# A change to a kernel

A Trainium2 kernel in raw Bass. Each change is traced through the code before it is run; then its result is given, and at the end why.

## The inputs

From the reference program:

~~~python
kernel_name = 'mk_prb_d2_jaxref_r8_d898b8'
~~~

The reference program's inputs, by name, type and shape:

~~~text
L0_attn_x: float32 [4, 512, 256]
L0_attn_w_q: float32 [256, 256]
L0_attn_w_k: float32 [256, 64]
L0_attn_w_v: float32 [256, 64]
L0_attn_w_o: float32 [256, 256]
L0_attn_attn_norm_w: float32 [256]
L0_attn_moe_norm_w: float32 [256]
L0_attn_gate_w: float32 [256, 8]
L0_attn_w1: float32 [8, 256, 128]
L0_attn_w3: float32 [8, 256, 128]
L0_attn_w2: float32 [8, 128, 256]
L0_ffn_W1: float32 [7, 256, 256]
L0_ffn_Wg: float32 [7, 256, 256]
L0_ffn_W2: float32 [7, 256, 256]
L0_ffn_Ws1: float32 [256, 256]
L0_ffn_Wsg: float32 [256, 256]
L0_ffn_Ws2: float32 [256, 256]
L0_ffn_gate_w: float32 [256, 7]
L0_ffn_gate_b: float32 [7]
L0_ffn_biases: float32 [7]
L1_attn_w_qkv: float32 [768, 256]
L1_attn_w_proj: float32 [256, 256]
L1_attn_b_proj: float32 [256]
L1_ffn_W_fc: float32 [1024, 256]
L1_ffn_W_proj: float32 [256, 1024]
~~~

## The kernel

This version passes the check below. Parts that the changes do not touch are left out, as marked.

~~~python
import concourse.bass as bass
from concourse import mybir
from contextlib import ExitStack
F32 = mybir.dt.float32
FR = mybir.dt.float32r
BF16 = mybir.dt.bfloat16
ALU = mybir.AluOpType
ACT = mybir.ActivationFunctionType
AX = mybir.AxisListType
P = 128
B, L, D = 4, 512, 256
NT = L // P
T = B * NT
DK = D // P
HQ, HKV, HD = 16, 4, 16
REP = HQ // HKV
QK = (HQ + HKV) * HD
QKV = QK + HKV * HD
EPS = 1e-5
BIG = -1e30
NE = 8
GW = 8 * (2 * B - 1)
HF, HM = 256, 128
H2, D2 = 8, 32
HID = 1024
HB = HID // P
GROUP = 64
NG = HID * D // P // GROUP
FEPS = 2.0 ** -23
TERN_EDGE = 257 / 512
PARTS = 6
ROWS = PARTS * HD
NEGP = 3
AUG = ROWS + NEGP
class Ring:
    def __init__(self, depth, uses):
        self.depth, self.total = depth, len(uses)
        self.index, self.by, self.count = {}, [], {"act": 0, "dve": 0}
        for r, (name, who) in enumerate(uses):
            self.index[name] = r
            self.count[who] += 1
            self.by.append((who, self.count[who]))
        assert self.total % depth == 0
    def full(self, b, name):
        return self.total * (b + 1) + self.index[name] + 1
SHARE = (4, 2, 1, 1)
P1 = [(g, t, range(j, j + SHARE[t])) for g in range(HKV) for t in range(NT) for j in range(0, REP, SHARE[t])]
P2 = [(g, kb, range(j, j + SHARE[3 - kb])) for g in range(HKV) for kb in range(NT)
      for j in range(0, REP, SHARE[3 - kb])]
P2_LAST = [max(n for n, (g, kb, _) in enumerate(P2) if NT * g + kb == s) for s in range(HQ)]
QT_DVE = (1, 3, 5)
ACT_TILES = 2
AV_LAG = 2
RING1 = Ring(3, [(("qkv", t), "act") for t in range(NT)]
             + [(("kt", g), "dve") for g in range(HKV)]
             + [(("qt", i), "dve" if i in QT_DVE else "act") for i in range(HQ // 2)]
             + [(("p1", n), "dve") for n in range(len(P1))]
             + [(("nt", i), "dve") for i in range(NT // 2)]
             + [(("p2", n), "act") for n in range(len(P2))]
# ... lines 60 to 69 left out
                 if s[0] in ("kv", "q", "vk", "h", "o1", "ot", "pr")])
KEEP = 3
SLOTS = 50
PLACES = dict(w1=0, w2=32, start=1, qkv=1, rope=4, split0=5, split1=3, qt=(2, 5, 7), p1=(1, 3, 5, 7, 9),
              p0=0, negm=2, nt=2, av=1, ot=1, ao=2, wo=1)
def layer1_body():
    slot = [0]
    body = []
    def experts(n):
        for _ in range(n):
            if slot[0] < SLOTS:
                body.append(("x", slot[0]))
                slot[0] += 1
    experts(PLACES["start"])
    body += [("qkv", t) for t in range(NT)]
    experts(PLACES["qkv"])
    body.append(("rope", 0))
    experts(PLACES["rope"])
    body.append(("split", 0))
    experts(PLACES["split0"])
    body.append(("split", 1))
    experts(PLACES["split1"])
    for g in range(HKV):
        body.append(("kt", g))
    for i in range(HQ // 2):
        body.append(("qt", i))
        if i in PLACES["qt"]:
            experts(1)
    experts(PLACES["p0"])
    for n in range(len(P1)):
        body.append(("p1", n))
        for j, at in ((1, PLACES["w1"]), (2, PLACES["w2"])):
            if n == at:
                body.append(("w", j))
            if n in (at + 2, at + 5, at + 8):
                body.append(("wl", 3 * j + (n - at - 2) // 3))
        if n % 11 in PLACES["p1"]:
            experts(1)
    body.append(("negm", 0))
    experts(PLACES["negm"])
    body += [("nt", i) for i in range(NT // 2)]
    experts(PLACES["nt"])
    for n in range(len(P2)):
        body.append(("p2", n))
        if n in P2_LAST[AV_LAG:]:
            body.append(("av", P2_LAST.index(n) - AV_LAG))
    experts(PLACES["av"])
    body += [("av", s) for s in range(HQ - AV_LAG, HQ)]
    experts(PLACES["ot"])
    for t in range(NT):
        body.append(("ot", t))
    experts(PLACES["ao"])
    body += [("ao", k) for k in range(DK)]
    experts(PLACES["wo"])
    body += [("wo", t) for t in range(NT // 2)]
    experts(SLOTS)
    body += [("norm", 0)]
    return body
BODY1 = layer1_body()
def build(nc, x, cs, mask, ident, tri, w_qkv, w_o, anw, mnw, gate_f, gate_m, gate_b, bias_f,
          w_ffn, w_moe, w_qkv2, b_proj2, w_tern, out):
    ctx, att, first, late, raws, exp, acts = (ExitStack() for _ in range(7))
    def mem(name, shape, dt=F32, where=ctx):
        return where.enter_context(nc.sbuf_tensor(name, shape, dt))
    def sem(name):
        return ctx.enter_context(nc.semaphore(name))
    with ctx:
# ... lines 137 to 140 left out
        idf = mem("idf", [P, P])
        idb = mem("idb", [P, P], BF16)
# ... lines 143 to 176 left out
        qkv = mem("qkv", [P, NT, QK], F32, att)
        rq = mem("rq", [P, NT, QK], F32, att)
        rt = [mem(f"rt{i}", [P, NT, QK // 2], F32, att) for i in range(2)]
        ks = mem("ks", [P, NT, HKV, PARTS, HD], BF16, att)
        vaug = mem("vaug", [P, NT, HKV, 32], F32, att)
        kT = mem("kT", [P, HKV, L], BF16, att)
        qT = mem("qT", [P, HQ, L], BF16, att)
# ... lines 184 to 189 left out
        ve2 = mem("ve2", [P, NT], F32, att)
        r2 = mem("r2", [P, NT], F32, att)
        union = mem("union", [P, 2 * REP * L], F32, first)
        qs = union[:, 0:NT * PARTS * D // 2].bitcast(BF16).rearrange("p (t h s c) -> p t h s c", t=NT, h=HQ, s=PARTS)
        q_rot = rq[:, :, 0:D].rearrange("p t (h c) -> p t h c", c=HD)
        k_rot = rq[:, :, D:QK].rearrange("p t (h c) -> p t h c", c=HD)
        def q_tile(t):
            return rq[:, t, 0:D].rearrange("p (h o c) -> p h o c", o=1, c=HD).to_broadcast([P, HQ, 3, HD])
        PT = [v.rearrange("p (j q) -> p j q", j=REP) for v in
              (union[:, 0:4 * REP * P], union[:, 4 * REP * P:7 * REP * P],
               qkv[:, :, :].rearrange("p t c -> p (t c)")[:, 0:2 * REP * P], union[:, 7 * REP * P:8 * REP * P])]
# ... lines 201 to 246 left out
        PS = [ctx.enter_context(nc.psum_tensor(f"PS{i}", [P, 512], F32)) for i in range(8)]
        OACC = PS[3]
        YB, SUMS = PS[5:7], PS[7]
# ... lines 250 to 257 left out
        pool_set, pool_body1 = sem("pool_set"), sem("pool_body1")
        a_full = [sem("a_full1"), sem("a_full2")]
        a_free = [{w: sem(f"a_free_{w}{i}") for w in ("act", "dve")} for i in (1, 2)]
        rope_re, rope_im, split_h, split_r, split_m, split_l = map(
            sem, ["rope_re", "rope_im", "split_h", "split_r", "split_m", "split_l"])
        neg_in, negm_ready, sel_done, av_done, o_out, ao_hi = map(
            sem, ["neg_in", "negm_ready", "sel_done", "av_done", "o_out", "ao_hi"])
        ssq_ready, ve2_ready, r2_ready, hm_ready = map(sem, ["ssq_ready", "ve2_ready", "r2_ready", "hm_ready"])
        XS = [{n: sem(f"expert_{n}_{i}") for n in ("raw_in", "split", "g_full", "u_full", "silu", "t_done",
# ... lines 267 to 274 left out
        held = [sem("held_act"), sem("held_pool")]
# ... lines 276 to 278 left out
        def flat(t):
            return t[:, :, :].rearrange("p k c -> p (k c)")
        tb2, traw2 = (v[:, :, :, :].rearrange("p a g c -> p (a g) c") for v in (tb, traw))
        tabs2, tsc2, tth2 = (v[:, :, :].rearrange("p a g -> p (a g)") for v in (tabs, tscb, tth))
        def rope_views(i):
            def pairs(v):
                return v.rearrange("p t (h c two) -> p t h c two", c=HD // 2, two=2)
            src, dst = pairs(qkv[:, :, :]), pairs(rq[:, :, :])
            shape = [P, NT, HQ + HKV, HD // 2]
            cos, sin = (cs_s[:, c, :, :].rearrange("p t (o c) -> p t o c", o=1).to_broadcast(shape) for c in (0, 1))
            tmp = rt[i][:, :, :].rearrange("p t (h c) -> p t h c", c=HD // 2)
            return src[:, :, :, :, 0], src[:, :, :, :, 1], cos, sin, dst[:, :, :, :, i], tmp
        O_CREDIT = 4
        class Chain:
            def __init__(self, eng, semaphore, base=0):
                self.eng, self.sem, self.base, self.n = eng, semaphore, base, 0
            def __call__(self, instruction):
                instruction.then_inc(self.sem, 1)
                self.n += 1
                self.eng.wait_ge(self.sem, self.base + self.n)
        def hold(eng, counted):
            eng.sem_inc(counted, 1)
        def ring_done(ring, i, b, r):
            who, n = ring.by[r]
            return a_free[i][who], ring.count[who] * b + n + ring.count[who]
        def wait_full(eng, ring, i, b, name):
            eng.wait_ge(a_full[i], ring.full(b, name))
            return PS[ring.index[name] % ring.depth]
        def wait_done(eng, ring, i, b, name):
            eng.wait_ge(*ring_done(ring, i, b, ring.index[name]))
        def take_bank(eng, ring, i, b, name):
            r = ring.index[name]
            if r >= ring.depth:
                eng.wait_ge(*ring_done(ring, i, b, r - ring.depth))
            else:
                who, n = ring.by[ring.total - ring.depth + r]
                eng.wait_ge(a_free[i][who], ring.count[who] * b + n)
            return PS[r % ring.depth]
        def emptied(ins, ring, i, name):
            who, _ = ring.by[ring.index[name]]
            ins.then_inc(a_free[i][who], 1)
        def three(eng, psum, pairs, first=True, last=True):
            n = 0
            for (ah, al, bh, bl) in pairs:
                for lhs, rhs in ((ah, bh), (ah, bl), (al, bh)):
                    ins = eng.matmul(psum, lhs, rhs, start=first and n == 0, stop=last and n == 3 * len(pairs) - 1)
                    n += 1
            return ins
        BANKS = [dict(g=[PS[4]], u=[PS[5]], o=[[PS[6], PS[7]]]),
                 dict(g=[PS[0], PS[1]], u=[PS[2], PS[3]], o=[[PS[4], PS[5]], [PS[6], PS[7]]])]
        BLOCKS = [HF // P, HM // P]
        HALVES = [8 * BLOCKS[0], 8 * BLOCKS[1]]
        def w_view(i, q, which):
            W = (Wh, Wl)[which][q]
            if i == 0:
                v = W[:, :].rearrange("p (m k c) -> p m k c", m=3, k=2)
                return v[:, 0], v[:, 1], v[:, 2]
            v = W[:, 0:4 * HM].rearrange("p (k m c) -> p m k c", m=2, k=2)
            return v[:, 0], v[:, 1], W[:, 4 * HM:4 * HM + D].rearrange("p (k c) -> p k c", k=1)
        def pe_up(eng, i, b, n, m, gate):
# ... lines 339 to 341 left out
            if gate and m == 0 and c == 0:
                eng.wait_ge(s["split"], 2 * b + q + 1)
            eng.wait_ge(s["silu" if gate else "t_done"], HALVES[i] * b + h + 1)
            bank = banks[h % len(banks)]
            j = 0 if gate else 1
# ... lines 347 to 366 left out
        def act_silu(eng, i, b, h):
            s = XS[i]
            eng.wait_ge(s["g_full"], HALVES[i] * b + h + 1)
            eng.wait_ge(s["lo_done"], HALVES[i] * b + h + 1)
            g = BANKS[i]["g"]
            eng.activation(hid_t[h % 2][:, :], g[h % len(g)][:, :], ACT.Silu).then_inc(s["silu"], 1)
        def act_hi(eng, i, b, h):
            s, n, m = XS[i], h // BLOCKS[i], h % BLOCKS[i]
            eng.wait_ge(s["t_done"], HALVES[i] * b + h + 1 + len(BANKS[i]["u"]))
            eng.wait_ge(s["o_full"], 16 * b + 2 * n - 2 + O_CREDIT)
            eng.activation(hid_h[n % 2][m][:, :], hid_t[h % 2][:, :], ACT.Copy).then_inc(s["hi_done"], 1)
        def dve_product(eng, i, b, h):
            s = XS[i]
            eng.wait_ge(s["u_full"], HALVES[i] * b + h + 1)
            eng.wait_ge(s["silu"], HALVES[i] * b + h + 1 + len(BANKS[i]["g"]))
            u = BANKS[i]["u"]
            eng.tensor_tensor(hid_t[h % 2][:, :], hid_t[h % 2][:, :], u[h % len(u)][:, :], ALU.mult)\
               .then_inc(s["t_done"], 1)
        def pool_lo(eng, i, b, h):
            s, n, m = XS[i], h // BLOCKS[i], h % BLOCKS[i]
            eng.wait_ge(s["hi_done"], HALVES[i] * b + h + 1)
            eng.tensor_tensor(hid_l[n % 2][m][:, :], hid_t[h % 2][:, :], hid_h[n % 2][m][:, :].bitcast(F32),
                              ALU.subtract).then_inc(s["lo_done"], 1)
        def dve_add(eng, i, b, n, part):
            s, q, c = XS[i], n // 4, n % 4
            eng.wait_ge(s["o_full"], 16 * b + 2 * n + part + 1 + O_CREDIT)
            eng.wait_ge(s["acc_done"], 16 * b + 2 * n + part + 1)
            bank = BANKS[i]["o"][n % len(BANKS[i]["o"])][part]
            for ti in range(2):
                t = NT * c + 2 * part + ti
                w = comb[i][:, t, 2 * b + q:2 * b + q + 1] if isinstance(b, int) else \
                    comb[i][:, t, bass.ds(2 * b + q, 1)]
                ins = eng.scalar_tensor_tensor(out=acc[:, t, :], in0=bank[:, ti * D:(ti + 1) * D], scalar=w,
                                               in1=acc[:, t, :], op0=ALU.mult, op1=ALU.add)
            ins.then_inc(s["acc_done"], 1)
        def expert_step(i, k, who, eng, b, last=False):
# ... lines 403 to 441 left out
        STATS = (22, 25, 28)
        MOE_FIRST, MOE_STEPS = range(-8, 0), 4 * 8
        def bodies(eng):
            with eng.Fori(0, B - 1) as b:
                yield b, False
            yield B - 1, True
# ... lines 448 to 460 left out
        def dve_normalise(eng, f, b):
            eng.wait_ge(rstd_ready, (0, None, B + 1)[f] + b + 1)
            for t in range(NT * b, NT * b + NT):
                ins = eng.tensor_scalar(xn[:, t, :], acc[:, t, :], mv[:, t, 0:1], rstd[:, t:t + 1],
                                        ALU.subtract, ALU.mult)
            ins.then_inc(norm_ready, 1)
        def front_bank(b, k):
            return PS[(DK * b + k) % 6]
# ... lines 469 to 490 left out
        def pe_logits(eng, f, b):
            eng.wait_ge(tr_done, 2 * B * f + DK * (b + 1))
            if b == 0:
                eng.wait_ge(gates_set, 1)
            n, place = 0, slice(8 * (B - 1 - b), 8 * (2 * B - 1 - b))
            for k in range(DK):
                tok = slice(b * L, (b + 1) * L)
                for g, xt in ((gh, xTh), (gl, xTh), (gh, xTl)):
                    ins = eng.matmul(PS[7][0:8 * B, :], g[f][:, k, place], xt[:, k, tok],
                                     start=b == 0 and n == 0, stop=b == B - 1 and n == 5)
                    n += 1
            ins.then_inc(lt_full, 1)
        def pe_logits_back(eng, f):
            eng.wait_ge(lt_out, f + 1)
            for t in range(NT):
                ins = eng.transpose(PS[6][:, t * 8 * B:(t + 1) * 8 * B], lgT[f][:, t * P:(t + 1) * P],
                                    idf[0:8 * B, 0:8 * B])
            ins.then_inc(log_full, 1)
        def act_front(eng, f):
            for b in range(B):
                for k in range(DK):
                    eng.wait_ge(tr_full, 2 * B * f + 2 * b + k + 1)
                    scale = mnw_s[:, k:k + 1] if f == 1 else 1.0
                    eng.activation(xTh[:, k, b * L:(b + 1) * L], front_bank(b, k)[:, :], ACT.Copy,
                                   scale=scale).then_inc(tr_hi, 1)
        def act_route(eng, f):
            eng.wait_ge(log_out, f + 1)
            eng.activation(gexp[:, :, 0:7 + f], glog[:, :, 0:7 + f], ACT.Exp).then_inc(exp_ready, 1)
        def act_logits(eng, f):
            eng.wait_ge(lt_full, B * (f + 1))
            eng.activation(lgT[f], PS[7][0:8 * B, :], ACT.Copy).then_inc(lt_out, 1)
        def dve_front_split(eng, f):
            for b in range(B):
                for k in range(DK):
                    eng.wait_ge(tr_hi, 2 * B * f + 2 * b + k + 1)
                    low, bank = xTl[:, k, b * L:(b + 1) * L], front_bank(b, k)[:, :]
                    high = xTh[:, k, b * L:(b + 1) * L].bitcast(F32)
                    if f == 1:
                        ins = eng.scalar_tensor_tensor(out=low, in0=bank, scalar=mnw_s[:, k:k + 1], in1=high,
                                                       op0=ALU.mult, op1=ALU.subtract)
                    else:
                        ins = eng.tensor_tensor(low, bank, high, ALU.subtract)
                    ins.then_inc(tr_done, 1)
# ... lines 534 to 573 left out
        def split_weights(who, eng, i, b, j, piece=None):
# ... lines 575 to 586 left out
        def load_expert(sp, i, b, j):
            s, n = XS[i], (6 * HF, 4 * HM + D)[i]
            if j > 0:
                sp.wait_ge(s["split"], 2 * b + j)
            src = (w_ffn, w_moe)[i]
            row = src[2 * b + j] if isinstance(b, int) else src[bass.ds(2 * b + j, 1)].rearrange("o p c -> p (o c)")
            sp.dma_start(wraw[:, 0:n], row).then_inc(s["raw_in"], 16)
        @block.sync
        def _(sp):
# ... lines 596 to 598 left out
            load_expert(sp, 0, 0, 0)
            def load_columns(parts, b, loaded):
                for part, own in zip((xTh, xTl), parts):
                    cols = slice(b * L, (b + 1) * L) if isinstance(b, int) else bass.ds(b * L, L)
                    sp.dma_start(own[:, :, :].bitcast(F32), part[:, :, :].bitcast(F32)[:, :, cols])\
                        .then_inc(loaded, 16)
            def place_negm(b):
                wait_done(sp, RING1, 0, b, ("nt", NT // 2 - 1))
                for part in range(NEGP):
                    sp.dma_start(qT[ROWS + part:ROWS + part + 1, :, :], negT[part * HQ:(part + 1) * HQ, :])\
                        .then_inc(neg_in, 16)
# ... lines 610 to 612 left out
            with sp.Fori(0, B - 1) as b:
                load_expert(sp, 0, b, 1)
                sp.wait_ge(a_full[0], RING1.full(b, ("qkv", NT - 1)))
                load_columns((xc_h, xc_l), b + 1, xc_in)
                load_expert(sp, 0, b, 2)
                place_negm(b)
            load_expert(sp, 0, B - 1, 1)
            load_expert(sp, 0, B - 1, 2)
            place_negm(B - 1)
            sp.wait_ge(XS[0]["split"], NE + 1)
            load_expert(sp, 1, 0, 0)
            sp.wait_ge(hm_ready, B)
# ... lines 625 to 627 left out
            for b, last in bodies(sp):
                load_expert(sp, 1, b, 1)
                if not last:
                    load_expert(sp, 1, b, 2)
            sp.wait_ge(XS[1]["split"], NE)
            sp.wait_ge(tr_done, 4 * B + DK)
            load_columns((xd_h, xd_l), 0, xd_in)
            sp.wait_ge(tr_done, 6 * B)
            with sp.Fori(0, B - 1) as b:
                sp.wait_ge(a_full[1], RING2.full(b, ("h", HB - 1)))
                load_columns((xd_h, xd_l), b + 1, xd_in)
            sp.wait_ge(stored, 16 * B)
        @block.scalar
        def _(act):
# ... lines 642 to 671 left out
            with act.Fori(0, B) as b:
                for name, k in BODY1:
# ... lines 674 to 682 left out
                        emptied(act.activation(vaug[:, k, :, 0:HD],
                                               bank[:, QK:QKV].rearrange("p (g c) -> p g c", c=HD),
                                               ACT.Copy, scale=factor), RING1, 0, (name, k))
                    elif (name, k) == ("split", 0):
                        act.wait_ge(rope_re, b + 1)
                        act.wait_ge(rope_im, b + 1)
                        for t in range(ACT_TILES):
                            act.activation(qs[:, t, :, 0:3, :], q_tile(t), ACT.Copy)
                        for slot in (0, 3, 5):
                            ins = act.activation(ks[:, :, :, slot, :], k_rot, ACT.Copy)
                        ins.then_inc(split_h, 1)
                    elif (name, k) == ("split", 1):
                        act.wait_ge(split_r, b + 1)
                        act.activation(qs[:, :, :, 3, :], q_rot, ACT.Copy)
                        act.activation(ks[:, :, :, 1, :], k_rot, ACT.Copy).then_inc(split_m, 1)
                    elif name == "qt" and k not in QT_DVE:
                        bank = wait_full(act, RING1, 0, b, (name, k))
                        emptied(act.activation(qT[0:ROWS, 2 * k:2 * k + 2, :],
                                               bank[0:ROWS, :].bitcast(BF16).rearrange("p (h l) -> p h l", h=2),
                                               ACT.Copy), RING1, 0, (name, k))
                    elif name == "p2":
                        g, kb, heads = P2[k]
                        s, w = NT * g + kb, L - kb * P
                        bank = wait_full(act, RING1, 0, b, (name, k))
                        if g > 0 and heads[0] == 0:
                            act.wait_ge(av_done, HQ * b + s - 3)
                        emptied(act.activation(PT[kb][:, heads[0]:heads[-1] + 1, :],
                                               bank[:, 0:len(heads) * w].rearrange("p (j q) -> p j q", q=w),
                                               ACT.Exp, scale=HD ** -0.5), RING1, 0, (name, k))
                    elif name == "ao":
                        bank = wait_full(act, RING1, 0, b, (name, k))
                        act.activation(aoT_h[:, k, :], bank[:, :], ACT.Copy).then_inc(ao_hi, 1)
                    elif name == "wo":
                        wait_done(act, RING1, 0, b, (name, k))
# ... lines 717 to 778 left out
        def _(pool):
# ... lines 780 to 784 left out
            def pool_rstd(before, b):
                mine = slice(NT * b, NT * b + NT)
                pool.wait_ge(var_ready, before + b + 1)
                pool.tensor_tensor(rstd[:, mine], var_e[:, mine], halves[:, 0:NT], ALU.pow).then_inc(rstd_ready, 1)
# ... lines 789 to 803 left out
            pool.tensor_tensor(wa_l[:, :, :], wa_raw, wa_h[:, :, :].bitcast(F32), ALU.subtract)
            pool.tensor_tensor(wo_l[:, :, :], wo_raw, wo_h[:, :, :].bitcast(F32), ALU.subtract).then_inc(weights_set, 1)
            with pool.Fori(0, B) as b:
                for name, k in BODY1:
# ... lines 808 to 811 left out
                    elif name == "rope":
                        wait_done(pool, RING1, 0, b, ("qkv", NT - 1))
                        even, odd, cos, sin, dst, tmp = rope_views(1)
                        pool.tensor_tensor(dst, even, sin, ALU.mult)
                        pool.tensor_tensor(tmp, odd, cos, ALU.mult).then_inc(pool_body1, 1)
                        pool.wait_ge(pool_body1, b + 1)
                        pool.tensor_tensor(dst, dst, tmp, ALU.add).then_inc(rope_im, 1)
                    elif name == "av":
                        kb = k % NT
                        pool.wait_ge(*ring_done(RING1, 0, b, RING1.index[("p2", P2_LAST[k])]))
                        hold(pool, held[1])
                        diag = PT[kb][:, :, 0:P]
# ... lines 824 to 880 left out
        def _(dve):
# ... lines 882 to 897 left out
            link(dve.tensor_tensor(small[:, :], small[:, :], rstd[:, :], ALU.mult))
            dve.tensor_scalar(var_e[:, :], small[:, :], EPS, None, ALU.add).then_inc(var_ready, 1)
            dve_front_split(dve, 0)
            dve_route(dve, 0, link)
            with dve.Fori(0, B) as b:
                chain = Chain(dve, dve_body1, CHAIN1 * b)
                for name, k in BODY1:
                    if name == "x":
                        expert_step(0, k, "dve", dve, b)
                    elif name == "rope":
                        wait_done(dve, RING1, 0, b, ("qkv", NT - 1))
                        even, odd, cos, sin, dst, tmp = rope_views(0)
                        dve.tensor_tensor(dst, even, cos, ALU.mult)
                        chain(dve.tensor_tensor(tmp, odd, sin, ALU.mult))
                        dve.tensor_tensor(dst, dst, tmp, ALU.subtract).then_inc(rope_re, 1)
                    elif (name, k) == ("split", 0):
                        dve.wait_ge(rope_re, b + 1)
                        dve.wait_ge(rope_im, b + 1)
                        for t in range(ACT_TILES, NT):
                            ins = dve.tensor_copy(qs[:, t, :, 0:3, :], q_tile(t))
                        chain(ins)
                        dve.wait_ge(split_h, b + 1)
                        dve.tensor_tensor(q_rot, q_rot, qs[:, :, :, 0, :], ALU.subtract)
                        dve.tensor_tensor(k_rot, k_rot, ks[:, :, :, 0, :], ALU.subtract)\
                           .then_inc(split_r, 1)
                    elif (name, k) == ("split", 1):
                        dve.wait_ge(split_r, b + 1)
                        dve.tensor_copy(qs[:, :, :, 4, :], q_rot)
                        dve.tensor_copy(ks[:, :, :, 4, :], k_rot)
                        dve.wait_ge(split_m, b + 1)
                        dve.tensor_tensor(qs[:, :, :, 5, :], q_rot, qs[:, :, :, 3, :], ALU.subtract)
                        dve.tensor_tensor(ks[:, :, :, 2, :], k_rot, ks[:, :, :, 1, :], ALU.subtract)\
                           .then_inc(split_l, 1)
                    elif name == "kt":
                        bank = wait_full(dve, RING1, 0, b, (name, k))
                        emptied(dve.tensor_copy(kT[0:ROWS, k, :], bank[0:ROWS, 0:L // 2].bitcast(BF16)),
                                RING1, 0, (name, k))
                    elif name == "qt" and k in QT_DVE:
                        bank = wait_full(dve, RING1, 0, b, (name, k))
                        emptied(dve.tensor_copy(qT[0:ROWS, 2 * k:2 * k + 2, :],
                                                bank[0:ROWS, :].bitcast(BF16).rearrange("p (h l) -> p h l", h=2)),
                                RING1, 0, (name, k))
                    elif name == "nt":
                        bank = wait_full(dve, RING1, 0, b, (name, k))
                        emptied(dve.tensor_copy(negT[:, 2 * k * P:2 * (k + 1) * P],
# ... lines 943 to 950 left out
                    elif name == "negm":
                        wait_done(dve, RING1, 0, b, ("p1", len(P1) - 1))
                        chain(dve.tensor_scalar(mx[:, :, :], mx[:, :, :], -1.0, None, ALU.mult))
                        for part in range(2):
# ... lines 955 to 1003 left out
                    def groups(v):
                        return v[:, gs].rearrange("p (g o) -> p g o", o=1).to_broadcast([P, 16, GROUP])
# ... lines 1006 to 1078 left out
        def _(pe):
# ... lines 1080 to 1089 left out
            with pe.Fori(0, B) as b:
                for name, k in BODY1:
                    if name == "x":
                        expert_step(0, k, "pe", pe, b)
                    elif name == "qkv":
# ... lines 1095 to 1097 left out
                        tok = slice(k * P, k * P + P)
                        three(pe, bank[:, 0:QKV], [(xc_h[:, c, tok], xc_l[:, c, tok], wa_h[:, c, :], wa_l[:, c, :])
                                                   for c in range(DK)]).then_inc(a_full[0], 1)
                    elif name == "kt":
                        if k == 0:
                            pe.wait_ge(split_l, b + 1)
                        bank = take_bank(pe, RING1, 0, b, (name, k))
                        for t in range(NT):
                            ins = pe.transpose(bank[0:ROWS, t * P // 2:(t + 1) * P // 2].bitcast(BF16),
                                               ks[:, t, k, :, :].rearrange("p s c -> p (s c)"), idb[:, :])
                        ins.then_inc(a_full[0], 1)
                    elif name == "qt":
                        bank = take_bank(pe, RING1, 0, b, (name, k))
                        for j in range(2):
                            for t in range(NT):
                                n = (j * NT + t) * P // 2
                                h = 2 * k + j
                                ins = pe.transpose(bank[0:ROWS, n:n + P // 2].bitcast(BF16),
                                                   qs[:, t, h, 0:PARTS, :].rearrange("p s c -> p (s c)"), idb[:, :])
                        ins.then_inc(a_full[0], 1)
                    elif name == "p1":
                        g, t, heads = P1[k]
                        if k == 0:
                            wait_done(pe, RING1, 0, b, ("kt", HKV - 1))
                            wait_done(pe, RING1, 0, b, ("qt", HQ // 2 - 1))
                            wait_done(pe, RING1, 0, b, ("qt", HQ // 2 - 2))
                        bank = take_bank(pe, RING1, 0, b, (name, k))
                        for n, j in enumerate(heads):
                            c = n * (t + 1) * P
                            pe.matmul(bank[:, c + t * P:c + (t + 1) * P], idb[:, :], mask_s[:, :], start=True,
                                      stop=False, skip_group_check=True)
                            ins = pe.matmul(bank[:, c:c + (t + 1) * P], qT[0:ROWS, REP * g + j, t * P:(t + 1) * P],
                                            kT[0:ROWS, g, 0:(t + 1) * P], start=False, stop=True,
                                            skip_group_check=True)
                        ins.then_inc(a_full[0], 1)
                    elif name == "nt":
                        if k == 0:
                            pe.wait_ge(negm_ready, b + 1)
                        bank = take_bank(pe, RING1, 0, b, (name, k))
                        for j in range(2):
                            ins = pe.transpose(bank[0:PARTS * HQ, j * P // 2:(j + 1) * P // 2].bitcast(BF16),
                                               negp[:, 2 * k + j, :, :].rearrange("p s h -> p (s h)"), idb[:, :])
                        ins.then_inc(a_full[0], 1)
                    elif name == "p2":
                        g, kb, heads = P2[k]
# ... lines 1143 to 1281 left out
                            ins = pe.matmul(SUMS[:, t:t + 1], h2sum[:, t * P:(t + 1) * P], ones[:, :],
                                            start=True, stop=True)
                        ins.then_inc(sums_full, 1)
CHAIN1, CHAIN2, CHAIN3 = 12, 8, 6
def kernel(**inputs):
    import numpy as np
    import concourse.bacc as bacc
    from concourse.bass_utils import run_bass_kernel_spmd as run
    a = {n[3:] if n.startswith("L0_") else n: np.asarray(v) for n, v in inputs.items()}
    def rows(w):
        return np.ascontiguousarray(w.reshape(-1, P, w.shape[-1]).transpose(1, 0, 2))
    def experts(per_expert):
        e = [np.concatenate([m.reshape(P, -1) for m in ms], 1) for ms in per_expert]
        return np.ascontiguousarray(np.stack(e + e[:1]))
    inv = (np.float32(1.0) / np.float32(10000.0) ** (np.arange(HD // 2, dtype=np.float32) / np.float32(HD // 2)))
    ang = np.arange(L, dtype=np.float32)[:, None] * inv.astype(np.float32)[None, :]
    cs = np.stack([np.cos(ang), np.sin(ang)]).astype(np.float32).reshape(2, NT, P, HD // 2).transpose(2, 0, 1, 3)
    low = np.arange(P)[:, None] >= np.arange(P)[None, :]
    tri = np.broadcast_to(np.arange(8)[None, :] < np.arange(8)[:, None], (P, 8, 8))
    def pad(v, n, before=0):
        return np.pad(v, [(0, 0)] * (v.ndim - 1) + [(before, n - before - v.shape[-1])])
    ffn = [(rows(w1), rows(wg), rows(w2)) for w1, wg, w2 in
           list(zip(a["ffn_W1"], a["ffn_Wg"], a["ffn_W2"])) + [(a["ffn_Ws1"], a["ffn_Wsg"], a["ffn_Ws2"])]]
    moe = [(w1[:P], w3[:P], w1[P:], w3[P:], w2) for w1, w3, w2 in zip(a["attn_w1"], a["attn_w3"], a["attn_w2"])]
    w_fc = a["L1_ffn_W_fc"].reshape(HB, P, D).transpose(1, 0, 2).reshape(P, -1)
    w_pr = a["L1_ffn_W_proj"].reshape(DK, P, HID).transpose(1, 0, 2).reshape(P, -1)
    arrays = {
        "x": a["attn_x"], "cs": cs, "mask": np.where(low, 0.0, BIG).astype(np.float32),
        "ident": np.eye(P, dtype=np.float32), "tri": tri.astype(np.float32),
        "w_qkv": rows(np.concatenate([a["attn_w_q"], a["attn_w_k"], a["attn_w_v"]], 1)),
        "w_o": rows(a["attn_w_o"]),
        "anw": a["attn_attn_norm_w"].reshape(DK, P).T, "mnw": a["attn_moe_norm_w"].reshape(DK, P).T,
        "gate_f": rows(pad(a["ffn_gate_w"], GW, 8 * (B - 1))), "gate_m": rows(pad(a["attn_gate_w"], GW, 8 * (B - 1))),
        "gate_b": pad(a["ffn_gate_b"], 8), "bias_f": pad(a["ffn_biases"], 8),
        "w_ffn": experts(ffn), "w_moe": experts(moe),
        "w_qkv2": rows(np.concatenate([a["L1_attn_w_qkv"].T, a["L1_attn_w_proj"].T], 1)).reshape(P, -1),
        "b_proj2": a["L1_attn_b_proj"], "w_tern": np.concatenate([w_fc, w_pr], 1),
    }
    nc = bacc.Bacc("TRN2", target_bir_lowering=False, num_devices=1)
    feeds, args = {}, {}
    for name, v in arrays.items():
        feeds[name + "_dram"] = v = np.ascontiguousarray(v)
        args[name] = nc.dram_tensor(name + "_dram", v.shape, mybir.dt.from_np(v.dtype), kind="ExternalInput").ap()
    out = nc.dram_tensor("out_dram", (B, L, D), F32, kind="ExternalOutput").ap()
    build(nc, out=out, **args)
    return run(nc, [feeds], core_ids=[0]).results[0]["out_dram"]
~~~

## The check

Each version is built for the chip and then run in the instruction-level simulator with its race detector on. The run must end, and the outputs must be finite and agree with the reference within bounds. A version can fail by a data race, a semaphore race, a deadlock, NaN or inf, wrong values, a read of memory that it has not written, or a refusal by the build. The simulator fills memory that was never written with NaN and refuses most reads of bytes that still belong to an earlier tile.

## Change 1, to the kernel above

~~~diff
--- before.py
+++ after.py
@@ -30,6 +30,7 @@
 TERN_EDGE = 257 / 512
 PARTS = 6
 ROWS = PARTS * HD
+Q_PARTS, K_PARTS = (0, 0, 0, 1, 1, 2), (0, 1, 2, 0, 1, 0)
 NEGP = 3
 AUG = ROWS + NEGP
 class Ring:
@@ -48,12 +49,10 @@
 P2 = [(g, kb, range(j, j + SHARE[3 - kb])) for g in range(HKV) for kb in range(NT)
       for j in range(0, REP, SHARE[3 - kb])]
 P2_LAST = [max(n for n, (g, kb, _) in enumerate(P2) if NT * g + kb == s) for s in range(HQ)]
-QT_DVE = (1, 3, 5)
-ACT_TILES = 2
+ROT = (2, 0, 1)
 AV_LAG = 2
 RING1 = Ring(3, [(("qkv", t), "act") for t in range(NT)]
-             + [(("kt", g), "dve") for g in range(HKV)]
-             + [(("qt", i), "dve" if i in QT_DVE else "act") for i in range(HQ // 2)]
+             + [(("rot", i), "dve") for i in ROT]
              + [(("p1", n), "dve") for n in range(len(P1))]
              + [(("nt", i), "dve") for i in range(NT // 2)]
              + [(("p2", n), "act") for n in range(len(P2))]
@@ -70,7 +69,7 @@
                  if s[0] in ("kv", "q", "vk", "h", "o1", "ot", "pr")])
 KEEP = 3
 SLOTS = 50
-PLACES = dict(w1=0, w2=32, start=1, qkv=1, rope=4, split0=5, split1=3, qt=(2, 5, 7), p1=(1, 3, 5, 7, 9),
+PLACES = dict(w1=0, w2=32, start=1, qkv=1, rope=4, rot=10, p1=(1, 3, 5, 7, 9),
               p0=0, negm=2, nt=2, av=1, ot=1, ao=2, wo=1)
 def layer1_body():
     slot = [0]
@@ -85,16 +84,9 @@
     experts(PLACES["qkv"])
     body.append(("rope", 0))
     experts(PLACES["rope"])
-    body.append(("split", 0))
-    experts(PLACES["split0"])
-    body.append(("split", 1))
-    experts(PLACES["split1"])
-    for g in range(HKV):
-        body.append(("kt", g))
-    for i in range(HQ // 2):
-        body.append(("qt", i))
-        if i in PLACES["qt"]:
-            experts(1)
+    body += [("rot", i) for i in ROT]
+    body += [("mid", i) for i in ROT]
+    experts(PLACES["rot"])
     experts(PLACES["p0"])
     for n in range(len(P1)):
         body.append(("p1", n))
@@ -177,7 +169,6 @@
         qkv = mem("qkv", [P, NT, QK], F32, att)
         rq = mem("rq", [P, NT, QK], F32, att)
         rt = [mem(f"rt{i}", [P, NT, QK // 2], F32, att) for i in range(2)]
-        ks = mem("ks", [P, NT, HKV, PARTS, HD], BF16, att)
         vaug = mem("vaug", [P, NT, HKV, 32], F32, att)
         kT = mem("kT", [P, HKV, L], BF16, att)
         qT = mem("qT", [P, HQ, L], BF16, att)
@@ -190,11 +181,15 @@
         ve2 = mem("ve2", [P, NT], F32, att)
         r2 = mem("r2", [P, NT], F32, att)
         union = mem("union", [P, 2 * REP * L], F32, first)
-        qs = union[:, 0:NT * PARTS * D // 2].bitcast(BF16).rearrange("p (t h s c) -> p t h s c", t=NT, h=HQ, s=PARTS)
-        q_rot = rq[:, :, 0:D].rearrange("p t (h c) -> p t h c", c=HD)
-        k_rot = rq[:, :, D:QK].rearrange("p t (h c) -> p t h c", c=HD)
-        def q_tile(t):
-            return rq[:, t, 0:D].rearrange("p (h o c) -> p h o c", o=1, c=HD).to_broadcast([P, HQ, 3, HD])
+        parts = [union[:, s * 3 * L // 2:(s + 1) * 3 * L // 2].bitcast(BF16).rearrange("p (i l) -> p i l", i=3)
+                 for s in range(3)]
+        rest = union[:, 9 * L // 2:9 * L // 2 + 3 * L].rearrange("p (i l) -> p i l", i=3)
+        def rot_rows(i):
+            return P if i < 2 else HKV * HD
+        def rot_in(t, i):
+            if i == 2:
+                return rq[:, t, D:QK].rearrange("p (h c) -> p c h", c=HD)
+            return rq[:, t, 0:D].rearrange("p (h i c) -> p i c h", i=2, c=HD)[:, i]
         PT = [v.rearrange("p (j q) -> p j q", j=REP) for v in
               (union[:, 0:4 * REP * P], union[:, 4 * REP * P:7 * REP * P],
                qkv[:, :, :].rearrange("p t c -> p (t c)")[:, 0:2 * REP * P], union[:, 7 * REP * P:8 * REP * P])]
@@ -258,8 +253,8 @@
         pool_set, pool_body1 = sem("pool_set"), sem("pool_body1")
         a_full = [sem("a_full1"), sem("a_full2")]
         a_free = [{w: sem(f"a_free_{w}{i}") for w in ("act", "dve")} for i in (1, 2)]
-        rope_re, rope_im, split_h, split_r, split_m, split_l = map(
-            sem, ["rope_re", "rope_im", "split_h", "split_r", "split_m", "split_l"])
+        rope_re, rope_im, split_h, split_m, split_l, qk_in = map(
+            sem, ["rope_re", "rope_im", "split_h", "split_m", "split_l", "qk_in"])
         neg_in, negm_ready, sel_done, av_done, o_out, ao_hi = map(
             sem, ["neg_in", "negm_ready", "sel_done", "av_done", "o_out", "ao_hi"])
         ssq_ready, ve2_ready, r2_ready, hm_ready = map(sem, ["ssq_ready", "ve2_ready", "r2_ready", "hm_ready"])
@@ -328,6 +323,11 @@
                  dict(g=[PS[0], PS[1]], u=[PS[2], PS[3]], o=[[PS[4], PS[5]], [PS[6], PS[7]]])]
         BLOCKS = [HF // P, HM // P]
         HALVES = [8 * BLOCKS[0], 8 * BLOCKS[1]]
+        def place_k(eng, s):
+            eng.dma_start(kT[s * HD:(s + 1) * HD, :, :], parts[K_PARTS[s]][0:HKV * HD, 2, :]).then_inc(qk_in, 16)
+        def place_q(eng, s):
+            eng.dma_start(qT[s * HD:(s + 1) * HD, :, :].rearrange("c (h i) l -> c h i l", i=2),
+                          parts[Q_PARTS[s]][:, 0:2, :]).then_inc(qk_in, 16)
         def w_view(i, q, which):
             W = (Wh, Wl)[which][q]
             if i == 0:
@@ -602,6 +602,18 @@
                     cols = slice(b * L, (b + 1) * L) if isinstance(b, int) else bass.ds(b * L, L)
                     sp.dma_start(own[:, :, :].bitcast(F32), part[:, :, :].bitcast(F32)[:, :, cols])\
                         .then_inc(loaded, 16)
+            def place_high(b):
+                sp.wait_ge(split_h, 3 * b + 3)
+                for s in range(PARTS):
+                    if K_PARTS[s] == 0:
+                        place_k(sp, s)
+                for s in range(PARTS):
+                    if Q_PARTS[s] == 0:
+                        place_q(sp, s)
+            def place_low(b):
+                sp.wait_ge(split_l, 3 * b + 3)
+                place_k(sp, 2)
+                place_q(sp, 5)
             def place_negm(b):
                 wait_done(sp, RING1, 0, b, ("nt", NT // 2 - 1))
                 for part in range(NEGP):
@@ -614,9 +626,13 @@
                 load_expert(sp, 0, b, 1)
                 sp.wait_ge(a_full[0], RING1.full(b, ("qkv", NT - 1)))
                 load_columns((xc_h, xc_l), b + 1, xc_in)
+                place_high(b)
+                place_low(b)
                 load_expert(sp, 0, b, 2)
                 place_negm(b)
             load_expert(sp, 0, B - 1, 1)
+            place_high(B - 1)
+            place_low(B - 1)
             load_expert(sp, 0, B - 1, 2)
             place_negm(B - 1)
             sp.wait_ge(XS[0]["split"], NE + 1)
@@ -683,23 +699,21 @@
                         emptied(act.activation(vaug[:, k, :, 0:HD],
                                                bank[:, QK:QKV].rearrange("p (g c) -> p g c", c=HD),
                                                ACT.Copy, scale=factor), RING1, 0, (name, k))
-                    elif (name, k) == ("split", 0):
-                        act.wait_ge(rope_re, b + 1)
-                        act.wait_ge(rope_im, b + 1)
-                        for t in range(ACT_TILES):
-                            act.activation(qs[:, t, :, 0:3, :], q_tile(t), ACT.Copy)
-                        for slot in (0, 3, 5):
-                            ins = act.activation(ks[:, :, :, slot, :], k_rot, ACT.Copy)
-                        ins.then_inc(split_h, 1)
-                    elif (name, k) == ("split", 1):
-                        act.wait_ge(split_r, b + 1)
-                        act.activation(qs[:, :, :, 3, :], q_rot, ACT.Copy)
-                        act.activation(ks[:, :, :, 1, :], k_rot, ACT.Copy).then_inc(split_m, 1)
-                    elif name == "qt" and k not in QT_DVE:
-                        bank = wait_full(act, RING1, 0, b, (name, k))
-                        emptied(act.activation(qT[0:ROWS, 2 * k:2 * k + 2, :],
-                                               bank[0:ROWS, :].bitcast(BF16).rearrange("p (h l) -> p h l", h=2),
-                                               ACT.Copy), RING1, 0, (name, k))
+                    elif name == "rot":
+                        bank, n = wait_full(act, RING1, 0, b, (name, k)), rot_rows(k)
+                        act.activation(parts[0][0:n, k, :], bank[0:n, :], ACT.Copy).then_inc(split_h, 1)
+                    elif name == "mid":
+                        n = rot_rows(k)
+                        wait_done(act, RING1, 0, b, ("rot", k))
+                        act.activation(parts[1][0:n, k, :], rest[0:n, k, :], ACT.Copy).then_inc(split_m, 1)
+                        if k == ROT[-1]:
+                            act.wait_ge(split_m, 3 * b + 3)
+                            hold(act, held[0])
+                            for s in range(PARTS):
+                                if K_PARTS[s] == 1:
+                                    place_k(act, s)
+                                if Q_PARTS[s] == 1:
+                                    place_q(act, s)
                     elif name == "p2":
                         g, kb, heads = P2[k]
                         s, w = NT * g + kb, L - kb * P
@@ -910,33 +924,16 @@
                         dve.tensor_tensor(dst, even, cos, ALU.mult)
                         chain(dve.tensor_tensor(tmp, odd, sin, ALU.mult))
                         dve.tensor_tensor(dst, dst, tmp, ALU.subtract).then_inc(rope_re, 1)
-                    elif (name, k) == ("split", 0):
-                        dve.wait_ge(rope_re, b + 1)
-                        dve.wait_ge(rope_im, b + 1)
-                        for t in range(ACT_TILES, NT):
-                            ins = dve.tensor_copy(qs[:, t, :, 0:3, :], q_tile(t))
-                        chain(ins)
-                        dve.wait_ge(split_h, b + 1)
-                        dve.tensor_tensor(q_rot, q_rot, qs[:, :, :, 0, :], ALU.subtract)
-                        dve.tensor_tensor(k_rot, k_rot, ks[:, :, :, 0, :], ALU.subtract)\
-                           .then_inc(split_r, 1)
-                    elif (name, k) == ("split", 1):
-                        dve.wait_ge(split_r, b + 1)
-                        dve.tensor_copy(qs[:, :, :, 4, :], q_rot)
-                        dve.tensor_copy(ks[:, :, :, 4, :], k_rot)
-                        dve.wait_ge(split_m, b + 1)
-                        dve.tensor_tensor(qs[:, :, :, 5, :], q_rot, qs[:, :, :, 3, :], ALU.subtract)
-                        dve.tensor_tensor(ks[:, :, :, 2, :], k_rot, ks[:, :, :, 1, :], ALU.subtract)\
+                    elif name == "rot":
+                        bank, n = wait_full(dve, RING1, 0, b, (name, k)), rot_rows(k)
+                        dve.wait_ge(split_h, 3 * b + ROT.index(k) + 1)
+                        emptied(dve.tensor_tensor(rest[0:n, k, :], bank[0:n, :], parts[0][0:n, k, :], ALU.subtract),
+                                RING1, 0, (name, k))
+                    elif name == "mid":
+                        n = rot_rows(k)
+                        dve.wait_ge(split_m, 3 * b + ROT.index(k) + 1)
+                        dve.tensor_tensor(parts[2][0:n, k, :], rest[0:n, k, :], parts[1][0:n, k, :], ALU.subtract)\
                            .then_inc(split_l, 1)
-                    elif name == "kt":
-                        bank = wait_full(dve, RING1, 0, b, (name, k))
-                        emptied(dve.tensor_copy(kT[0:ROWS, k, :], bank[0:ROWS, 0:L // 2].bitcast(BF16)),
-                                RING1, 0, (name, k))
-                    elif name == "qt" and k in QT_DVE:
-                        bank = wait_full(dve, RING1, 0, b, (name, k))
-                        emptied(dve.tensor_copy(qT[0:ROWS, 2 * k:2 * k + 2, :],
-                                                bank[0:ROWS, :].bitcast(BF16).rearrange("p (h l) -> p h l", h=2)),
-                                RING1, 0, (name, k))
                     elif name == "nt":
                         bank = wait_full(dve, RING1, 0, b, (name, k))
                         emptied(dve.tensor_copy(negT[:, 2 * k * P:2 * (k + 1) * P],
@@ -1098,29 +1095,18 @@
                         tok = slice(k * P, k * P + P)
                         three(pe, bank[:, 0:QKV], [(xc_h[:, c, tok], xc_l[:, c, tok], wa_h[:, c, :], wa_l[:, c, :])
                                                    for c in range(DK)]).then_inc(a_full[0], 1)
-                    elif name == "kt":
-                        if k == 0:
-                            pe.wait_ge(split_l, b + 1)
-                        bank = take_bank(pe, RING1, 0, b, (name, k))
+                    elif name == "rot":
+                        if k == ROT[0]:
+                            pe.wait_ge(rope_re, b + 1)
+                            pe.wait_ge(rope_im, b + 1)
+                        bank, n = take_bank(pe, RING1, 0, b, (name, k)), rot_rows(k)
                         for t in range(NT):
-                            ins = pe.transpose(bank[0:ROWS, t * P // 2:(t + 1) * P // 2].bitcast(BF16),
-                                               ks[:, t, k, :, :].rearrange("p s c -> p (s c)"), idb[:, :])
-                        ins.then_inc(a_full[0], 1)
-                    elif name == "qt":
-                        bank = take_bank(pe, RING1, 0, b, (name, k))
-                        for j in range(2):
-                            for t in range(NT):
-                                n = (j * NT + t) * P // 2
-                                h = 2 * k + j
-                                ins = pe.transpose(bank[0:ROWS, n:n + P // 2].bitcast(BF16),
-                                                   qs[:, t, h, 0:PARTS, :].rearrange("p s c -> p (s c)"), idb[:, :])
+                            ins = pe.transpose(bank[0:n, t * P:(t + 1) * P], rot_in(t, k), idf[:, :])
                         ins.then_inc(a_full[0], 1)
                     elif name == "p1":
                         g, t, heads = P1[k]
                         if k == 0:
-                            wait_done(pe, RING1, 0, b, ("kt", HKV - 1))
-                            wait_done(pe, RING1, 0, b, ("qt", HQ // 2 - 1))
-                            wait_done(pe, RING1, 0, b, ("qt", HQ // 2 - 2))
+                            pe.wait_ge(qk_in, 16 * 2 * PARTS * (b + 1))
                         bank = take_bank(pe, RING1, 0, b, (name, k))
                         for n, j in enumerate(heads):
                             c = n * (t + 1) * P
@@ -1282,7 +1268,7 @@
                             ins = pe.matmul(SUMS[:, t:t + 1], h2sum[:, t * P:(t + 1) * P], ones[:, :],
                                             start=True, stop=True)
                         ins.then_inc(sums_full, 1)
-CHAIN1, CHAIN2, CHAIN3 = 12, 8, 6
+CHAIN1, CHAIN2, CHAIN3 = 11, 8, 6
 def kernel(**inputs):
     import numpy as np
     import concourse.bacc as bacc
~~~

### Trace

1. Diff in order, no judgement.
- Constants: `Q_PARTS, K_PARTS` added; `QT_DVE`, `ACT_TILES` go; `ROT = (2, 0, 1)`.
- `RING1`: 12 `kt`/`qt` uses become 3 `rot` uses, all "dve".
- `PLACES` and `layer1_body`: split/kt/qt steps become `rot` x3, `mid` x3, then 10 expert slots.
- Memory: `ks` goes; `qs` in `union` becomes `parts[0..2]` and `rest`; `rot_rows` and `rot_in` are added.
- Semaphores: `split_r` goes, `qk_in` comes.
- `place_k`/`place_q`: SBUF-to-SBUF DMAs into `kT`/`qT`.
- SP: `place_high`, `place_low`. ACT: `rot`, `mid`, four DMAs. DVE: `rot`, `mid`. PE: fp32 transposes, new wait at p1 0. `CHAIN1` 12 to 11.

2. Ring arithmetic. The total falls by 9, so the modulus-3 assertion stays true. qkv takes indices 0..3, then rot 2, 0, 1 take 4, 5, 6, hence banks PS[1], PS[2], PS[0]; p1 0 is index 7, PS[1]. The DVE counts of the rots are 1, 2, 3. PE's `take_bank` for index 4 waits for qkv 1 and for index 6 waits for qkv 3; index 7 waits for rot 2 through `a_free` dve. Body order equals ring order because both iterate `ROT`. `ring_done` includes a seed of `ring.count[who]`; the seeding lines are left out. Each bank is released by its DVE instruction alone. Could ACT still be reading it? DVE first waits `split_h` at `3 * b + ROT.index(k) + 1`, which the ACT copy increments, so ACT has finished. That also prevents ACT and DVE from reading one bank together.

3. Values through the transpose. `rot_in(t, 0)` reads `(h i c)` with h=8, i=2, c=16 and gives [128, 16, 8], so PSUM row c*8+h holds head 2h+i. For i=2 it is [128, 16, 4], row c*4+g, 64 rows. Input is fp32, `idf` is fp32 and the output is fp32: four pieces of 128 columns fill 512 words, exactly one 2 KiB bank. The PSUM page says a transpose writes its input dtype. Is the two-dimensional free pattern legal as an operand? The SBUF page gives operands dim 0 for partitions and element steps for later dims; steps of 1 and 32 elements fit that form. Whether the builder's `transpose` compares ranks is not printed and the Trainium skill does not say; the element count matches the 128 or 64 output rows. A small uncertainty remains.

4. DMA ordering of elements. `place_q` has destination [16, 8, 2, 512] and source [128, 2, 512]. Source row c*8+h, index i, goes to partition s*16+c, head 2h+i, which is what `REP * g + j` later indexes. `place_k`: source row c*4+g, index 2, goes to partition s*16+c, group g. The written shapes differ in rank. The retained `place_negm` likewise pairs [1, 16, 512] with 16 rows of 512, so ranks need not agree. On the SBUF side dim 0 alone steps partitions as written, and the later destination dims stay within a row, as the DMA page demands. Counts: 16*8*2*512 = 128*2*512, and 16*4*512 = 64*512.

5. Split algebra. `parts[0]` is the bf16 bank, `rest` = bank minus `parts[0]`, `parts[1]` is bf16 `rest`, `parts[2]` = `rest` minus `parts[1]`. The six slots pair (0,0), (0,1), (0,2), (1,0), (1,1), (2,0), the six products of old: q was h,h,h,m,m,l and k was h,m,l,h,m,h. Index 2 is written only in rows 0:64. `place_k` reads `0:HKV * HD`, and `place_q` reads indices 0:2 over all 128 rows. No unwritten byte is read.

6. Placement count. High: K slots 0, 3, 5 and Q slots 0, 1, 2, six DMAs. Middle on ACT: K 1, 4 and Q 3, 4, four. Low: K 2, Q 5, two. Twelve times 16 is 192 = `16 * 2 * PARTS`. PE waits 192, 384, 576, 768 for b = 0..3. Could batch b+1 DMAs fill batch b's count? They need `split_h` or `split_m` of b+1, which need PE's rot of b+1, after its p1 wait of b. Only the full sum is awaited, so two issuing queues on one semaphore do no harm.

7. Producers before the DMA reads. SP waits `split_h >= 3b+3` for `parts[0]` and `split_l >= 3b+3` for `parts[2]`. ACT waits its own `split_m >= 3b+3` before issuing, which matters because a DMA issue is not ordered by earlier ACT work. ACT `mid` reads `rest` after `wait_done(... ("rot", k))`; DVE `mid` waits `split_m` at 3b+1, 3b+2, 3b+3, and the covering ACT waits show DVE's earlier writes of `rest` complete. Each producer/consumer pair is covered.

8. Reuse of `union`. `parts` take columns 0..2304 and `rest` takes 2304..3840 of 4096. PT[0], PT[1], PT[3] overlay them. In one batch, does an Exp into PT meet a DMA still reading `parts`? ACT's p2 waits `a_full` from PE p2, after `qk_in` is full; DVE's reads of `rest` precede `split_l`, hence the low DMAs, hence `qk_in`. Into the next batch, ACT's rot write waits for PE's rot, behind PE's earlier PT reads; the PE page says MATMULs complete in program order. Pool's work on PT precedes the consuming matmuls, though parts of that handoff are unprinted and untouched.

9. Reuse of `kT`, `qT`, `rq`. A new DMA into `kT`/`qT` rows 0:96 follows `split_h` or `split_m`/`split_l`, so PE's rot of b, so all PE p2 reads of b-1. `place_negm` writes rows 96..98, disjoint. The old `rq` is overwritten by rope of b+1 after qkv 3 of b+1 is drained, which follows PE's rot transposes of b. PE reads `rq` after both `rope_re` and `rope_im`.

10. Deadlock question. SP in trip b: `load_expert(0,b,1)` waits `split >= 2b+1`, available from the preamble or w2 of the previous body; then qkv; then placements; then `load_expert(0,b,2)` waits `split >= 2b+2`, produced by Pool's last low piece of w1, at p1 8. The placements sit before that wait, so p1 can start. The peeled last trip repeats the order. ACT issues its DMAs before p1, and no rot or mid waits for anything later in the body.

11. Expert slots. Before p1 0: 1+1+4+10 = 16, against 17 before. At p1 32: 31 against 32. Whether weight waits fit rests on `expert_step`, `pe_up`, `pe_down` and `split_weights`, partly left out. With 50 slots for 16 halves, about three each, the first expert's halves end near slot 25 and its last `down` at slot 29, below 31, and the second begins near 24, above 16. No conflict shows. Total stays 50 through `experts(SLOTS)`.

12. Chain and hold. The removed `chain(ins)` in split 0 is the only lost link: 12-1 = 11, matching `CHAIN1`. `hold(act, held[0])` increments a counter with no printed waiter. DVE's SBUF input pairs both start at partition 0, and `rot` takes one PSUM input; ACT and DVE write SBUF. Removing `ks` frees 3 KiB per partition.

13. Weighing. Nothing printed breaks. The riskiest accesses are the twelve DMAs out of `parts` into `kT`/`qT`, closed by `pe.wait_ge(qk_in, 16 * 2 * PARTS * (b + 1))` for the readers and by `a_full` through `split_h`/`split_m` against older readers. Residual doubt is the builder's view of the strided transpose operand. The forecast is a pass.

Verdict before the run: it passes the check (chance of passing: 82 in 100).

### Result

The version was refused by the build.

~~~text
AssertionError: matmul: the stationary operand (lhsT) lowers to [[1280, 128], [1, 16], [16, 4]], which must be a [K, M] pattern with exactly one free dimension (got 3 dims including the partition dim); slice or rearrange lhsT so its free dims merge (the compiler back end: "RHS AP can only have one free dimension")
  line 1312, in kernel: build(nc, out=out, **args)
  line 1075, in build: @block.tensor
  line 1104, in _: ins = pe.transpose(bank[0:n, t * P:(t + 1) * P], rot_in(t, k), idf[:, :])
~~~

## Trying a fix

The message says that the stationary operand of `pe.transpose`, `rot_in(t, k)`, lowers to 1280-element partition rows (`NT * QK`), then 16 elements at step 1 and 4 at step 16. That is `i == 2`, the first of `ROT`: channel before head over keys stored head by head. Those two free dims cannot merge. The query branch of `rot_in`, 16 at step 1 and 8 at step 32, has the same slip. A repair must give each transpose an operand with one free dimension and, with `place_k` and `place_q` as they are, keep the order channel, then head, because they read that row order. Merely transposing in stored order would need many per-head DMAs. The rope already writes `rq` through strided elementwise views, so it can store the permuted order itself, in three pieces of at most three free dims.

~~~diff
--- before.py
+++ after.py
@@ -188,7 +188,5 @@
             return P if i < 2 else HKV * HD
         def rot_in(t, i):
-            if i == 2:
-                return rq[:, t, D:QK].rearrange("p (h c) -> p c h", c=HD)
-            return rq[:, t, 0:D].rearrange("p (h i c) -> p i c h", i=2, c=HD)[:, i]
+            return rq[:, t, i * P:i * P + rot_rows(i)]
         PT = [v.rearrange("p (j q) -> p j q", j=REP) for v in
               (union[:, 0:4 * REP * P], union[:, 4 * REP * P:7 * REP * P],
@@ -277,11 +275,18 @@
         tabs2, tsc2, tth2 = (v[:, :, :].rearrange("p a g -> p (a g)") for v in (tabs, tscb, tth))
         def rope_views(i):
-            def pairs(v):
-                return v.rearrange("p t (h c two) -> p t h c two", c=HD // 2, two=2)
-            src, dst = pairs(qkv[:, :, :]), pairs(rq[:, :, :])
-            shape = [P, NT, HQ + HKV, HD // 2]
-            cos, sin = (cs_s[:, c, :, :].rearrange("p t (o c) -> p t o c", o=1).to_broadcast(shape) for c in (0, 1))
-            tmp = rt[i][:, :, :].rearrange("p t (h c) -> p t h c", c=HD // 2)
-            return src[:, :, :, :, 0], src[:, :, :, :, 1], cos, sin, dst[:, :, :, :, i], tmp
+            views = []
+            for r in range(3):
+                m = rot_rows(r)
+                if r < 2:
+                    src = qkv[:, :, 0:D].rearrange("p t (h i c two) -> p i two t h c", i=2, c=HD // 2, two=2)[:, r]
+                else:
+                    src = qkv[:, :, D:QK].rearrange("p t (h c two) -> p two t h c", c=HD // 2, two=2)
+                dst = rq[:, :, r * P:r * P + m].rearrange("p t (c two h) -> p two t h c", two=2, h=m // HD)[:, i]
+                shape = [P, NT, m // HD, HD // 2]
+                cos, sin = (cs_s[:, c, :, :].rearrange("p t (o c) -> p t o c", o=1).to_broadcast(shape)
+                            for c in (0, 1))
+                tmp = rt[i][:, :, r * P // 2:(r * P + m) // 2].rearrange("p t (h c) -> p t h c", c=HD // 2)
+                views.append((src[:, 0], src[:, 1], cos, sin, dst, tmp))
+            return views
         O_CREDIT = 4
         class Chain:
@@ -826,9 +831,12 @@
                     elif name == "rope":
                         wait_done(pool, RING1, 0, b, ("qkv", NT - 1))
-                        even, odd, cos, sin, dst, tmp = rope_views(1)
-                        pool.tensor_tensor(dst, even, sin, ALU.mult)
-                        pool.tensor_tensor(tmp, odd, cos, ALU.mult).then_inc(pool_body1, 1)
+                        for even, odd, cos, sin, dst, tmp in rope_views(1):
+                            pool.tensor_tensor(dst, even, sin, ALU.mult)
+                            ins = pool.tensor_tensor(tmp, odd, cos, ALU.mult)
+                        ins.then_inc(pool_body1, 1)
                         pool.wait_ge(pool_body1, b + 1)
-                        pool.tensor_tensor(dst, dst, tmp, ALU.add).then_inc(rope_im, 1)
+                        for _, _, _, _, dst, tmp in rope_views(1):
+                            ins = pool.tensor_tensor(dst, dst, tmp, ALU.add)
+                        ins.then_inc(rope_im, 1)
                     elif name == "av":
                         kb = k % NT
@@ -921,8 +929,11 @@
                     elif name == "rope":
                         wait_done(dve, RING1, 0, b, ("qkv", NT - 1))
-                        even, odd, cos, sin, dst, tmp = rope_views(0)
-                        dve.tensor_tensor(dst, even, cos, ALU.mult)
-                        chain(dve.tensor_tensor(tmp, odd, sin, ALU.mult))
-                        dve.tensor_tensor(dst, dst, tmp, ALU.subtract).then_inc(rope_re, 1)
+                        for even, odd, cos, sin, dst, tmp in rope_views(0):
+                            dve.tensor_tensor(dst, even, cos, ALU.mult)
+                            ins = dve.tensor_tensor(tmp, odd, sin, ALU.mult)
+                        chain(ins)
+                        for _, _, _, _, dst, tmp in rope_views(0):
+                            ins = dve.tensor_tensor(dst, dst, tmp, ALU.subtract)
+                        ins.then_inc(rope_re, 1)
                     elif name == "rot":
                         bank, n = wait_full(dve, RING1, 0, b, (name, k)), rot_rows(k)
~~~

Each stationary operand becomes 128 or 64 adjacent elements of `rq`, ordered channel then head, so PSUM rows and both placements keep their meaning. The rope's three pieces cover the same elements of `rq` and `rt`. Each group increments once, on its last instruction, so `CHAIN1` stays 11 and memory is unchanged. New risk lies in the builder's handling of the longer views; hidden risk lies in the placement DMAs of unequal rank and in the left-out expert schedule. A pass is more likely. Chance of passing: 77 in 100.

The patched version passed the check.

The pass confirms that contiguous slices of `rq` are accepted by `pe.transpose` and that rope, placements and counts agree with them in the check; the patched version was not run on a chip. The patch cures the fault and keeps the change whole: twelve placement DMAs, no added wait. It gives up the single rope instructions: three per engine and batch become nine. No hunk was tested alone.

## Why change 1 failed

The rule comes from the build's message: the stationary operand of a matmul is `[K, M]`, with exactly one free dimension, and `pe.transpose` passes its data in that role. Here the two free dims, 16 at step 1 and 4 at step 16, would merge only if the outer step equalled the inner step times the inner count. Before the change, the `ks` and `qs` views were flattened by `"p s c -> p (s c)"`, each a contiguous run of 96 elements.

On a chip. The build refuses this version, so no program exists and nothing reaches a chip.

The trace in hindsight. Step 3 went wrong. It worked out the operand's shape, [128, 16, 4], and asked about "the two-dimensional free pattern". It then answered from the SBUF page's general form for operands and from the element count. That form tells how an operand is addressed; it does not make every such pattern legal as the stationary side of a matmul. The operand's role had to be tested too.

The printed code gave the warning. Each replaced transpose flattened its input to one free dimension, while the new `"p (h c) -> p c h"` permutes dims. Step 13 named the doubt and still forecast a pass.

Step 4 leaned on the retained `place_negm` for DMA rank, and step 11 closed on estimated slot numbers (near 24 and 25) for experts whose code is partly left out. The patched version passed with both unchanged, so neither hid a fault that the check finds, but the slot numbers remain estimates. The ring, semaphore and `CHAIN1` counts of steps 2, 6 and 12 hold on a recount.

To carry over. When a change feeds a rearranged view to `transpose` or as a matmul's `lhsT`, write out its [step, count] pairs and check that the free dims merge into one. If they do not, the operand must be changed; one repair, used here, is to put the permutation into the instructions that produce the data.
